# A change to a kernel

A Trainium2 kernel in raw Bass for eight cores. Each change is traced through the code before it is run; then its result is given, and at the end why.

## The inputs

From the reference program:

~~~python
kernel_name = 'mk_hybrid_d1_jaxref_1024_1b0abb'
~~~

The reference program's inputs, by name, type and shape, before any split over the cores:

~~~text
L0_attn_a_x: float32 [8, 2048, 1024]
L0_attn_a_Wq: float32 [1024, 1024]
L0_attn_a_Wk: float32 [1024, 1024]
L0_attn_a_Wv: float32 [1024, 1024]
L0_attn_a_Wo: float32 [1024, 1024]
L0_attn_a_bo: float32 [1024]
L0_attn_a_lambda_q1: float32 [64]
L0_attn_a_lambda_k1: float32 [64]
L0_attn_a_lambda_q2: float32 [64]
L0_attn_a_lambda_k2: float32 [64]
L0_attn_a_delta_gain: float32 [8]
L0_attn_a_cos_head_delta: float32 [8]
L0_attn_a_cos_logit_scale_raw: float32 []
L0_attn_a_subln_weight: float32 [128]
L0_attn_b_W_qkv: float32 [1024, 3072]
L0_attn_b_W_o: float32 [1024, 1024]
L0_ffn_kernel: float32 [1024, 1024]
L0_ffn_bias: float32 [1024]
L0_ffn_a: float32 [1024, 16]
L0_ffn_b: float32 [16, 1024]
~~~

## The kernel

This version passes the check below. Parts that the changes do not touch are left out, as marked.

~~~python
import contextlib
import math
import numpy as np
import concourse.bass as bass
import concourse.mybir as mybir
from concourse.bass_utils import run_bass_kernel_spmd
F32 = mybir.dt.float32
BF16 = mybir.dt.bfloat16
AX = mybir.AxisListType.X
OP = mybir.AluOpType
AF = mybir.ActivationFunctionType
N_CORES = 8
T = 2048
D = 1024
NCH = 8
QT = 512
NQT = T // QT
HA = 8
HB = 16
LAMBDA_INIT = 0.5
COS_MAX = 15.0
ALPHA = 0.5
RMS_EPS = 1e-5
LN_EPS = 1e-5
COS_EPS = 1e-6
EXPB_SHIFT = -4.0
MAGIC = 12582912.0
QA = 256
NKS = 8
E_RING = 4
G_RING = 3
S_RING = 3
EB_RING = 4
QB_RING = 3
T1_RING = (4, 3)
T2_RING = (2, 1)
VA = 129
VB = 65
NTB = T // 128
NUA = NQT * 2 * HA
NSA = NUA * NKS
def ap_of(t, offset, dims):
    return bass.AP(t.tensor if isinstance(t, bass.AP) else t, offset, dims)
def cols_bc(ap, n):
    return bass.AP(ap.tensor, ap.offset, [list(ap.ap[0]), list(ap.ap[1]), [0, n]])
def rows_bc(ap, n):
    return bass.AP(ap.tensor, ap.offset, [list(ap.ap[0]), [0, n], list(ap.ap[1])])
def col_bc(ap, n):
    return bass.AP(ap.tensor, ap.offset, [list(ap.ap[0]), [0, n]])
def every(ap, first, pitch, n):
    return bass.AP(ap.tensor, ap.offset + first, [list(ap.ap[0]), [pitch, n]])
def rows_of(dram, b, n=128):
    return ap_of(dram, b * n * D, [[D, n], [1, D]])
def blocks_of(ap, n):
    return bass.AP(ap.tensor, ap.offset, [list(ap.ap[0]), [128, n], [1, 128]])
def w_cols(dram, c0, n):
    return ap_of(dram, c0, [[D, 128], [128 * D, NCH], [1, n]])
def split(ap, n):
    m = ap.ap[1][1] // n
    return bass.AP(ap.tensor, ap.offset, [list(ap.ap[0]), [m, n], [1, m]])
def flat(ap):
    return bass.AP(ap.tensor, ap.offset, [list(ap.ap[0]), [1, ap.ap[1][1] * ap.ap[2][1]]])
def pair_of(ap):
    return bass.AP(ap.tensor, ap.offset, [list(ap.ap[0]), [VA, 2], [1, 128]])
def ring(n, i):
    return i % n, 16 * (i // n + 1)
# ... lines 67 to 70 left out
    def qk(kind, t, h):
        nonlocal g
        seq.append(("grp", kind, g, t, h, len(norms)))
        late.append(len(norms))
        norms.append((kind, g, t, h))
        g += 1
        if len(late) > 1:
            seq.append(("norm", late.pop(0)))
    def v(t, hf, tb):
        nonlocal g
        seq.append(("grp", "v", g, t, hf, tb))
        while late:
            seq.append(("norm", late.pop(0)))
        seq.append(("vout", g, t, hf, tb))
        g += 1
# ... lines 86 to 95 left out
        def next_v():
            t, hf, tb = todo.pop(0)
            v(t, hf, tb)
            if pair == 0 and hf == 1 and tb == 3:
                seq.extend(("dturn", 8 + 4 * t + i, g - 1) for i in range(4))
            if pair == 1:
                seq.append(("quant",))
# ... lines 103 to 127 left out
    def __init__(self):
        self.gens, self.calls, self.clock, self.credit, self.out = [], [], 0, 0.0, []
        self.n_ln = NTB
        self.group_bank, self.n_lora = [], 0
        self.banks = []
        self.turned, self.kept = set(), set()
        self.ln_at, self.f_at, self.l_at = {}, {}, {}
        self.made = set()
        self.o_at = {}
        self.turn_steps = 1
    def put(self, *label):
        self.out.append(label)
    def later(self, steps, fn):
        self.calls.append((self.clock + steps, fn))
# ... lines 142 to 145 left out
        for _, fn in due:
# ... lines 147 to 156 left out
    def take_bank(self):
        name, before = self.banks.pop(0)
        j = len(self.group_bank)
        self.group_bank.append((name, before))
        self.banks.append((name, j))
        return j
# ... lines 163 to 176 left out
    def layer_norm(self, b, second, then):
        i = self.n_ln
        self.n_ln += 1
        self.ln_at[b, second] = i
        self.put("ln_ag", b, i)
        def scale():
            self.put("ln_sc", b, i)
            self.later(4, apply)
        def apply():
            self.put("ln_ap", b, i, second)
            then(i)
        self.later(1, scale)
    def turn_ln(self, b, i):
        self.put("ln_turn", b, i)
        self.later(self.turn_steps, lambda: self.turned.add((b, i)))
# ... lines 192 to 216 left out
    def quant(self, pieces):
        for _ in range(pieces):
            self.put("quant")
            yield 0
    def prepare(self, pieces):
        for _ in range(pieces):
            self.put("prep")
            yield 0
# ... lines 225 to 243 left out
    def keep(self, b, i):
        self.put("xn3_st" if b // 4 == 2 else "xs_turn", b, i)
        self.kept.add(b)
# ... lines 247 to 263 left out
    def close(self, g, groups, first):
        e = groups[g - first]
        self.put("p_end", g)
        self.made.add(e)
        if e == ("k", NQT - 1, HA - 1):
            self.put("wo_load", g)
    def after_b(self, t):
        four = range(4 * t, 4 * t + 4)
        for b in four:
            yield from self.out_proj(b, False)
            self.layer_norm(b, "b2", lambda i, b=b: self.turn_ln(b, i))
        for b in four:
            yield from self.ffn(b, "b2", False)
            self.put("out_st", b)
            if b + 4 < NTB:
                self.put("xload", b + 4)
QUANT_PIECES = 71
PREP_PIECES = 34
QUANT_EARLY = 48
def project_order():
    def heads(kind, t):
        return [(kind, t, h) for h in range(HA)]
    def values(t):
        return [("v", t, hf, tb) for hf in range(2) for tb in range(4)]
    ahead = heads("k", 0) + heads("k", 1) + values(0) + heads("q", 0) + heads("q", 1)
    behind = [e for two in zip(values(1), heads("k", 2)) for e in two] + values(2) + heads("q", 2)
    return ahead, behind + heads("k", 3) + values(3) + heads("q", 3)
LAST_PAIR = 8
PACE_B = (4.2, 3, 3, 3.4)
# ... lines 293 to 295 left out
    def step(key, rate, cap):
        p.out = work.setdefault(key, [])
        p.step(rate, cap)
# ... lines 299 to 340 left out
def build_program():
# ... lines 342 to 345 left out
    def dram_in(name, shape):
        di[name] = nc.dram_tensor(name, list(shape), F32, kind="ExternalInput").ap()
# ... lines 348 to 364 left out
    d_out = nc.dram_tensor("out", [T, D], F32, kind="ExternalOutput").ap()
    d_x2t = nc.dram_tensor("x2", [T, D], F32, kind="Internal").ap()
    d_xn3 = nc.dram_tensor("xn3", [T, D], BF16, kind="Internal").ap()
    d_amax = nc.dram_tensor("amax", [128], F32, kind="Internal").ap()
    def sem(name):
        return base.enter_context(nc.semaphore(name))
    def sems(name, n):
        return [sem(f"{name}{i}") for i in range(n)]
    def sb(name, shape, dtype, stack=None):
        return (stack or base).enter_context(nc.sbuf_tensor(name, list(shape), dtype))
    def ps(name, stack, cols=QT):
        return stack.enter_context(nc.psum_tensor(name, [128, cols], F32))
    K = sb("K", (128, HA, T), BF16)
    V = sb("V", (128, 16, HB * VB), BF16)
    Q = sb("Q", (128, HA, T), BF16)
    wq = sb("wq", (128, NCH, D), BF16)
    x = sb("x", (128, 4, D), F32)
    xn = [sb(f"xn{i}", (128, NCH, QT), BF16) for i in range(2)]
    fab = sb("fab", (128, NCH, 16), BF16)
    cst = sb("cst", (128, 8), F32)
    wsc = sb("wsc", (128, 1), F32)
    lam = sb("lam", (128, 1), F32)
    gs = sb("gs", (128, HA), F32)
    cvec = sb("cvec", (128, HA), F32)
    lnc = sb("lnc", (128, HA), F32)
    c1e6 = sb("c1e6", (128, HA), F32)
    qscale = sb("qscale", (128, 2), F32)
    am = sb("am", (128, 160), F32)
    st = sb("st", (128, NTB, 18), F32)
    nident = sb("nident", (128, 128), BF16)
    Qn2 = sb("Qn", (128, 4, 128), BF16)
    Qn = [flat(Qn2[:, 2 * i:2 * i + 2, :]) for i in range(2)]
    lneps, lntiny, mhalf, shiftb, mone = (cst[:, i:i + 1] for i in range(5))
    s1 = contextlib.ExitStack()
    W3 = [sb(f"w3_{n}", (128, NCH, D), BF16, s1) for n in "qkv"]
    blk = sb("c_blk", (128, 128), BF16, s1)
    ident = sb("c_ident", (128, 128), BF16, s1)
    sc = sb("sc", (128, 400), F32, s1)
    sqb = [sb(f"sqb{i}", (128, QT), BF16, s1) for i in range(2)]
    rn = [sb(f"rn{i}", (128, QT), F32, s1) for i in range(2)]
    p1 = contextlib.ExitStack()
    pqk = [ps(f"pqk{i}", p1) for i in range(4)]
    pss = [ps(f"pss{i}", p1) for i in range(2)]
    pT = [ps(f"pT{i}", p1) for i in range(2)]
    p1.close()
    s1.close()
    s2 = contextlib.ExitStack()
    Wo = sb("Wo", (128, NCH, D), BF16, s2)
    fbb = sb("fbb", (128, D), BF16, s2)
    sel = sb("sel", (128, 128), BF16, s2)
    wkb0 = sb("wkb0", (128, NCH, D // 2), BF16, s2)
    lora = [sb(f"lora{i}", (128, 128), BF16, s2) for i in range(2)]
    s2a = contextlib.ExitStack()
    E = [sb(f"E{i}", (128, 2, 2, QA), BF16, s2a) for i in range(E_RING)]
    Sx = [sb(f"Sx{i}", (128, 2, 2 * QA), F32, s2a) for i in range(S_RING)]
    Gt = [sb(f"Gt{i}", (128, 2 * QA), BF16, s2a) for i in range(G_RING)]
    Yt = [sb(f"Yt{i}", (128, 2, 2 * VA), F32, s2a) for i in range(2)]
    z = sb("z", (128, 2, 128), F32, s2a)
    zz = sb("zz", (128, 2, 128), F32, s2a)
    yt = [sb(f"yt{i}", (128, 2, 128), BF16, s2a) for i in range(3)]
    cu = [sb(f"cu{i}", (128, 12), F32, s2a) for i in range(2)]
    s2a.close()
    qb = [sb(f"qb{i}", (128, QT), BF16, s2) for i in range(QB_RING)]
    qp = [sb(f"qp{i}", (128, QT), BF16, s2) for i in range(QB_RING)]
    perm = nident
    wvb = sb("wvb", (128, NCH, D), BF16, s2)
    Q0 = sb("Q0", (128, HA, QT), BF16, s2)
    ytb = [sb(f"ytb{i}", (128, 4, 128), BF16, s2) for i in range(2)] + [Qn2]
    tri = sb("c_tri", (128, 128), BF16, s2)
    rb = [sb(f"rb{i}", (128, 8), F32, s2) for i in range(2)]
    p2 = contextlib.ExitStack()
    pL = [ps(f"pL{i}", p2) for i in range(4)]
    pD = ps("pD", p2)
    pY = [ps(f"pY{i}", p2) for i in range(2)]
    pB = ps("pB", p2)
    p2.close()
    pS = [base.enter_context(nc.psum_tensor(f"pS{i}", [128, 2, QT], F32)) for i in range(2)]
    pBc = ps("pBc", base)
    pYb = [ps(f"pYb{i}", base) for i in range(2)]
    pBb = ps("pBb", base)
    bank_of = {"pB": pB[:, :], "pBb": pBb[:, :], "pBc": pBc[:, :]}
    for k in range(4):
        bank_of[f"pS{k}"] = pS[k // 2][:, k % 2, :]
    xm = [ap_of(xn[1][:, :, :], xn[1][:, :, :].offset + 1024 * i,
                [list(xn[1][:, :, :].ap[0]), [1, D]]) for i in range(4)]
    xnT = xn[0]
    Vb = V[:, :, :]
    Vf = V[:, :, :].bitcast(F32)
    def late_v(first):
        return ap_of(Vf, 8 * HB * VB // 2 + first, [list(Vf.ap[0]), [1, QT]])
    def q_tile(t):
        return Q[:, :, QT * t:QT * (t + 1)]
    EB = [xn[1][:, 2 * i:2 * i + 2, :] for i in range(EB_RING)]
    xb2 = [wvb[:, i, :] for i in range(4)]
    wk2 = [wkb0[:, :, :], q_tile(2)]
    wo2 = wk2
    xs = [q_tile(0), q_tile(1), K[:, :, QT * 3:QT * 4], xn[0][:, :, :]]
    Q2 = [Q0[:, :, :], q_tile(0), q_tile(1), q_tile(3)]
    cosb = [late_v(1024 * t) for t in range(2)] + [x[:, t, 0:QT] for t in range(2)]
    sinb = [late_v(1024 * t + QT) for t in range(2)] + [x[:, t, QT:2 * QT] for t in range(2)]
    early = [late_v(2048 + QT * i) for i in range(4)]
    late_ro = [x[:, 2 + i // 2, QT * (i % 2):QT * (i % 2 + 1)] for i in range(4)]
    Kf = K[:, :, :].bitcast(F32)
    def t1_of(n, t):
        return split(early[n % 4] if t < 2 else late_ro[n % 3], 2)
    def t2_of(n, t):
        return Kf[:, 4 + 2 * (n % 2):6 + 2 * (n % 2), QT:QT + QT // 2] if t < 2 else split(late_ro[3], 2)
    def heads_of_v(b, pitch, n, h0, nh):
        ap = V[:, b, :]
        return bass.AP(ap.tensor, ap.offset + pitch * h0, [list(ap.ap[0]), [pitch, nh], [1, n]])
    seq1, norms, n_grp1 = order_one()
    blocks = [(t, c, j) for t in range(NQT) for c in range(HB // 2) for j in range(4 * t + 4)]
    NB = len(blocks)
# ... lines 478 to 488 left out
    def turned(g):
        n = qk_no[groups2[g]]
        return pYb[n % 2][:, :] if g < len(ahead) else qp[n % QB_RING][:, :]
    def bank2(g):
        if g < len(ahead):
            return bank_of[f"pS{g % 4}"]
        return (pBb, pBc)[g % 2][:, :]
    def qa_unit(u):
        t, qs, h = u // (2 * HA), u // HA % 2, u % HA
        return h, slice(QT * t + QA * qs, QT * t + QA * (qs + 1))
    def on_pe(s):
        return s % 2 == 1
    def q_lo(t, j):
        return max(0, 128 * j - QT * t)
    def ln_rows(second, b):
        if second == "a2":
            return xm[b % 2]
        if second == "a3":
            return xm[2 + b % 2]
        return xb2[b % 4]
    d_x, d_w = sems("d_x", 4), sems("d_w", 6)
    d_c, d_sc, d_fa, d_fk, d_am = (sem(n) for n in ("d_c", "d_sc", "d_fa", "d_fk", "d_am"))
    d_nid, d_tri, d_wo = sem("d_nid"), sem("d_tri"), sem("d_wo")
    d_t1, d_yn, d_xt, d_x3 = sems("d_t1", 4), sems("d_yn", 4), sems("d_xt", 4), sems("d_x3", 4)
    d_x2, d_xs, d_yb, d_xb, d_out_s = (sems(n, 4) for n in ("d_x2", "d_xs", "d_yb", "d_xb", "d_out"))
    consts, ln_ag, ln_rs, ln_ap = (sem(n) for n in ("consts", "ln_ag", "ln_rs", "ln_ap"))
    turn_a, turn_v, t_act, t_ve = (sem(n) for n in ("turn_a", "turn_v", "t_act", "t_ve"))
    grp, evac, sq, ss, lnd, rs = (sem(n) for n in ("grp", "evac", "sq", "ss", "lnd", "rs"))
    sc_v, sc_a, lnc_a = sem("sc_v"), sem("sc_a"), sem("lnc_a")
    v_own, p_own = sem("v_own"), sem("p_own")
    qz, qz_r = sem("qz"), sem("qz_r")
    nid_v, z_po, wo_v, rows_v = (sem(n) for n in ("nid_v", "z_po", "wo_v", "rows_v"))
    qn, s_d, s_g, s_l, s_s, s_a, s_p, s_e, s_y = (
        sem(n) for n in ("qn", "s_d", "s_g", "s_l", "s_s", "s_a", "s_p", "s_e", "s_y"))
    yev, zz_po, rms_v, yt_po = (sem(n) for n in ("yev", "zz_po", "rms_v", "yt_po"))
    bg_mm, bg_ev = sem("bg_mm"), sem("bg_ev")
    g3, qb_a, p_ev, ro_w, ro_po = (sem(n) for n in ("g3", "qb_a", "p_ev", "ro_w", "ro_po"))
    pm3, d_perm, d_cs, d_qp = sem("pm3"), sem("d_perm"), sems("d_cs", 4), sems("d_qp", QB_RING)
    def qp_landed(n):
        return 64 * len(range(n, n_pm - 1, -QB_RING))
    vone, wo_po = sem("vone"), sem("wo_po")
    b_s, b_e, b_m, b_y, b_n, b_yt = (sem(n) for n in ("b_s", "b_e", "b_m", "b_y", "b_n", "b_yt"))
    def x_landed(b, stage):
        return 16 * (b // 4 + 1) + {"one": 0, "a": 64, "b": 128}[stage]
    def tensor_program(pe):
        def wait_turned(t):
            if t < 2:
                pe.wait_ge(t_act, 4 * t + 4)
                pe.wait_ge(t_ve, 4 * t + 4)
            else:
                for i in range(4):
                    pe.wait_ge(d_t1[i], 16 * (t - 1))
# ... lines 541 to 543 left out
        for e in seq1:
            if e[0] == "turn":
                b = e[1]
                pe.wait_ge(ln_ap, b + 1)
                for k in range(2):
                    if b:
                        pe.wait_ge((t_act, t_ve)[k], b)
                    for c in range(4):
                        col = 128 * (4 * k + c)
                        m = pe.matmul(pT[k][:, 128 * c:128 * (c + 1)], wq[:, b % 8, col:col + 128],
                                      ident[:, :], start=True, stop=True)
                    m.then_inc((turn_a, turn_v)[k], 1)
            elif e[0] == "grp":
# ... lines 557 to 559 left out
                i_w = {"q": 0, "k": 2, "v": 4}[kind] + (p if kind == "v" else p // 4)
                if i_w not in seen_w:
                    seen_w.add(i_w)
                    pe.wait_ge(d_w[i_w], 16)
                if t not in seen_t:
                    seen_t.add(t)
                    wait_turned(t)
                for c in range(NCH):
# ... lines 568 to 574 left out
            elif e[0] == "norm":
# ... lines 576 to 579 left out
                pe.matmul(pss[n % 2][:, :], blk[:, :], sqb[n % 2][:, :], start=True,
                          stop=True).then_inc(ss, 1)
        def background(label):
            kind = label[0]
# ... lines 584 to 591 left out
            def wait_bank():
                if before == "tanh":
                    pe.wait_ge(s_g, NSA)
                elif before == "exp":
                    pe.wait_ge(b_e, NB)
                elif before == "proj":
                    pe.wait_ge(p_ev, len(groups2))
                elif before is not None:
                    pe.wait_ge(bg_ev, before + 1)
# ... lines 601 to 623 left out
            elif kind == "o_bias":
                _, b, hf, _ = label
                if b == 0 and hf == 0:
                    pe.wait_ge(z_po, 1)
                    pe.wait_ge(d_fk, 160)
                pe.matmul(bank, sel[:, :], fbb[:, 512 * hf:512 * (hf + 1)], start=False,
                          stop=True).then_inc(bg_mm, 1)
            elif kind == "l_mm":
                _, b, c, _ = label
                if c == 0:
                    if b == 0 and not second:
                        pe.wait_ge(qz, 8)
                    if second:
# ... lines 637 to 642 left out
                if c == NCH - 1:
                    m.then_inc(bg_mm, 1)
            elif kind == "f_mm":
                _, b, hf, c, _ = label
                if c == 0:
                    wait_bank()
                pe.matmul(bank, xnT[:, c, 128 * (b % 4):128 * (b % 4 + 1)],
                          wq[:, c, 512 * hf:512 * (hf + 1)], start=c == 0, stop=False)
            else:
                _, b, hf, _ = label
                k, jl = l_at["b" if second else "a", b]
                pe.wait_ge(bg_ev, jl + 1)
                pe.matmul(bank, lora[k % 2][:, :], fbb[:, 512 * hf:512 * (hf + 1)], start=False,
                          stop=True).then_inc(bg_mm, 1)
        def step_l(s):
            h, qsl = qa_unit(s // NKS)
            if s >= 2:
                pe.wait_ge(s_s, s - 1)
                if on_pe(s):
                    pe.wait_ge(s_p, (s - 2) // 2 + 1)
            for jj in range(2):
                j = 2 * (s % NKS) + jj
                js, cs = slice(128 * j, 128 * (j + 1)), slice(QA * jj, QA * (jj + 1))
                pe.matmul(pL[2 * (s % 2)][:, cs], K[0:64, h, js], Q[0:64, h, qsl], start=True,
                          stop=True, tile_position=(0, 0))
                m = pe.matmul(pL[2 * (s % 2) + 1][:, cs], K[64:128, h, js], Q[64:128, h, qsl],
                              start=jj == 0 or not on_pe(s), stop=not on_pe(s),
                              tile_position=(64, 0), skip_group_check=on_pe(s))
            m.then_inc(s_l, 1)
        def step_a(s):
            pe.wait_ge(s_g, s + 1)
            pe.matmul(pL[2 * (s % 2) + 1][:, :], nident[:, :], Gt[s % G_RING][:, :], start=False,
                      stop=True, skip_group_check=True).then_inc(s_a, 1)
        def step_d(s):
            u = s // NKS
            h, _ = qa_unit(u)
            if s:
                pe.wait_ge(s_g, s)
            if s % NKS == 0:
                pe.wait_ge(qn, u + 1)
            for jj in range(2):
                j = 2 * (s % NKS) + jj
                m = pe.matmul(pD[:, QA * jj:QA * (jj + 1)], K[:, h, 128 * j:128 * (j + 1)],
                              Qn[u % 2], start=True, stop=True)
            m.then_inc(s_d, 1)
        def step_y(s):
            u, k = s // NKS, s % NKS
            h, _ = qa_unit(u)
            pe.wait_ge(s_e, s + 1)
            if k == 0 and u:
                pe.wait_ge(yev, 2 * u)
            for jj in range(2):
                for sg in range(2):
                    for b in range(2):
                        m = pe.matmul(pY[sg][:, VA * b:VA * (b + 1)],
                                      E[s % E_RING][:, sg, jj, 128 * b:128 * (b + 1)],
                                      V[:, 2 * k + jj, VA * h:VA * (h + 1)],
                                      start=k == 0 and jj == 0 and b == 0,
                                      stop=k == NKS - 1 and jj == 1, skip_group_check=True)
            m.then_inc(s_y, 1)
        in_b = [0]
        pe.wait_ge(evac, n_grp1)
        pe.wait_ge(d_fa, 16)
        pe.wait_ge(nid_v, 1)
        for s in range(-3, NSA + NKS):
            u, k = (s - NKS) // NKS, s % NKS
            if u < 0 or k == 0 or k >= 3:
                if 0 <= s - 1 < NSA:
                    step_y(s - 1)
# ... lines 712 to 717 left out
            if 0 <= s + 2 < NSA:
                step_l(s + 2)
            if 0 <= s + 1 < NSA and on_pe(s + 1):
                step_a(s + 1)
            for label in work.get(("a", s), ()):
                background(label)
        def project(g, c0, c1):
            e = groups2[g]
            kind, t = e[0], e[1]
            if c0 == 0:
                if g < 4:
                    pe.wait_ge(s_e, NSA)
                elif g < len(ahead):
                    pe.wait_ge(p_ev, g - 3)
# ... lines 732 to 758 left out
        def exchange(g):
# ... lines 760 to 768 left out
            else:
                pe.wait_ge(ro_w, n - 1)
            pe.matmul(turned(g), perm[:, :], qb[n % QB_RING][:, :], start=True, stop=True).then_inc(pm3, 1)
        for g in range(len(ahead)):
            project(g, 0, NCH)
# ... lines 774 to 782 left out
        def step_bs(s):
# ... lines 784 to 794 left out
            pe.matmul(pS[s % 2][:, 1, q0:QT], K[64:128, c, js], Q2[t][64:128, c, qsl], start=True,
                      stop=True, tile_position=(64, 0)).then_inc(b_s, 1)
        masked = [0]
        def step_by(s):
# ... lines 799 to 801 left out
            pe.wait_ge(b_e, s + 1)
            if 128 * j >= QT * t:
                masked[0] += 1
                pe.wait_ge(b_m, masked[0])
            for b in range(q_lo(t, j) // 128, 4):
# ... lines 807 to 811 left out
                for hd in range(2):
                    h = 2 * c + hd
                    c0 = 130 * (b % 2) + VB * hd
                    m = pe.matmul(pYb[k][:, c0:c0 + VB], e[:, hd, 128 * b:128 * (b + 1)],
                                  V[:, j, VB * h:VB * (h + 1)],
                                  start=j == 0 and b % 2 == 0 and hd == 0, stop=j == 4 * t + b,
                                  skip_group_check=True)
            m.then_inc(b_y, 1)
        in_b[0] = 1
        pe.wait_ge(ro_w, qk_no["q", 0, HA - 1] + 1)
        pe.wait_ge(vone, 1)
        for s in range(-2, NB + 5):
            first = s >= 2 and s - 2 < NB and blocks[s - 2][2] == 0
            if 0 <= s - 2 < NB and not first:
                step_by(s - 2)
            for label in work.get(("b", s), ()):
                background(label)
            if 0 <= s + 2 < NB:
                step_bs(s + 2)
            if first:
                step_by(s - 2)
        for i in range(n_late["end_b"]):
            for label in work["end_b", i]:
                background(label)
    def vector_program(ve):
        own = [0]
        def mark(inst):
            inst.then_inc(v_own, 1)
            own[0] += 1
        ve.memset(bass.AP(Vb.tensor, Vb.offset + 128, [list(Vb.ap[0]), [HB * VB, 16], [VA, HA]]), 1.0)
        ve.memset(lneps, LN_EPS)
        ve.memset(lntiny, 1e-30)
        ve.memset(mhalf, -0.5)
        ve.memset(shiftb, EXPB_SHIFT)
        ve.memset(mone, -1.0).then_inc(consts, 1)
        def ln_stats(b, hf):
            mark(ve.bn_stats(st[:, b, 6 * hf:6 * hf + 6], x[:, b % 4, 512 * hf:512 * (hf + 1)]))
        def ln_aggr(b):
            ve.wait_ge(v_own, own[0])
            ve.bn_aggr(st[:, b, 12:14], st[:, b, 0:12]).then_inc(ln_ag, 1)
        def quantize():
            for _ in range(8):
                yield
            for hf in range(2):
                ve.wait_ge(d_fk, 16 * (hf + 1))
                for i in range(4):
                    m = ve.reduce_max(am[:, 4 * hf + i:4 * hf + i + 1], x[:, i, :], AX,
                                      apply_absolute_value=True)
                    if hf == 0 and i == 3:
                        m.then_inc(qz_r, 1)
# ... lines 862 to 878 left out
            for hf in (1, 0):
# ... lines 880 to 883 left out
                for i in range(4):
                    mark(ve.tensor_scalar(x[:, i, :], x[:, i, :], qscale[:, 1:2], MAGIC, OP.mult, OP.add))
                    yield
                    ve.wait_ge(v_own, own[0])
# ... lines 888 to 895 left out
        def scalars():
# ... lines 897 to 908 left out
            ve.tensor_scalar(sc[:, 280:288], sc[:, 256:264], sc[:, 272:273], None,
                             OP.subtract).then_inc(sc_v, 1)
            ve.wait_ge(sc_a, 1)
            mark(ve.scalar_tensor_tensor(lam[:, :], sc[:, 290:291], LAMBDA_INIT, sc[:, 291:292], OP.add,
# ... lines 913 to 924 left out
        for e in seq1:
# ... lines 926 to 931 left out
            elif e[0] == "apply":
# ... lines 933 to 937 left out
                ve.tensor_scalar(wq[:, b % 8, :], x[:, b % 4, :], st[:, b, 12:13], st[:, b, 14:15],
                                 OP.subtract, OP.mult).then_inc(ln_ap, 1)
            elif e[0] == "turn":
                b = e[1]
# ... lines 942 to 955 left out
            elif e[0] == "vout":
                _, g, t, hf, tb = e
                ve.wait_ge(grp, g + 1)
                ve.tensor_copy(heads_of_v(4 * t + tb, VA, 128, 4 * hf, 4),
                               split(pqk[g % 4][:, :], 4)).then_inc(evac, 1)
        def prepare():
            for hf in range(2):
# ... lines 963 to 983 left out
            ve.wait_ge(v_own, own[0])
            ve.tensor_tensor(fbb[64:65, :], x[64:65, 0, :], fbb[64:65, :], OP.subtract).then_inc(rows_v, 1)
            yield
            yield
        prep = prepare()
        def background(label):
# ... lines 990 to 998 left out
            elif kind in ("o_add", "o_stat", "l_cp", "f_add", "f_stat"):
# ... lines 1000 to 1002 left out
                if kind in ("o_add", "f_add"):
                    cols = slice(512 * label[2], 512 * (label[2] + 1))
                    ve.wait_ge(bg_mm, j + 1)
                    if kind == "o_add":
                        if label[2] == 0:
                            ve.wait_ge(d_x[b % 4], x_landed(b, stage))
                        ve.tensor_tensor(x[:, b % 4, cols], bank, x[:, b % 4, cols],
                                         OP.add).then_inc(bg_ev, 1)
                    else:
                        ve.scalar_tensor_tensor(x[:, b % 4, cols], bank, qscale[:, 0:1],
                                                x[:, b % 4, cols], OP.mult, OP.add).then_inc(bg_ev, 1)
                elif kind == "l_cp":
                    k, _ = l_at[stage, b]
# ... lines 1016 to 1022 left out
            elif kind == "ln_ap":
# ... lines 1024 to 1032 left out
                        ve.wait_ge(d_fk, 160)
                    else:
                        ve.wait_ge(d_x3[(b - 2) % 4], 16 * ((b - 2) // 4 + 1))
                elif b >= 4:
                    ve.wait_ge(d_xb[b % 4], 16 * (b // 4))
                else:
                    ve.wait_ge(g3, len(groups2))
                ve.tensor_scalar(ln_rows(second, b), x[:, b % 4, :], st[:, b, 12:13], st[:, b, 15:16],
                                 OP.subtract, OP.mult).then_inc(ln_ap, 1)
        def step_s(s):
            ve.wait_ge(s_l, s + 1)
            ve.wait_ge(s_g, s + 1)
            if s >= S_RING:
                ve.wait_ge(s_e, s - S_RING + 1)
            sx, gt = Sx[s % S_RING], Gt[s % G_RING]
            m = ve.tensor_tensor(sx[:, 0, :], pL[2 * (s % 2)][:, :], gt[:, :], OP.add)
            if not on_pe(s):
                m = ve.tensor_tensor(sx[:, 1, :], pL[2 * (s % 2) + 1][:, :], gt[:, :], OP.subtract)
            m.then_inc(s_s, 1)
        def y_out(u, sg):
            if sg == 0:
                ve.wait_ge(s_y, NKS * (u + 1))
                if u >= 2:
                    ve.wait_ge(yt_po, u - 1)
            ve.tensor_copy(Yt[u % 2][:, sg, :], pY[sg][:, 0:2 * VA]).then_inc(yev, 1)
        def y_rms(u):
            ve.wait_ge(zz_po, u + 1)
            ve.reduce_sum(cu[u % 2][:, 6:8], zz[:, :, :], AX).then_inc(rms_v, 1)
        in_b = [0]
        ve.wait_ge(d_nid, 16)
        ve.tensor_scalar(nident[:, :], nident[:, :], -1.0, None, OP.mult).then_inc(nid_v, 1)
        for s in range(-3, NSA + NKS):
            u, k = (s - NKS) // NKS, s % NKS
            if u >= 0 and k == 1:
                y_out(u, 1)
# ... lines 1068 to 1075 left out
        def project(g):
            e = groups2[g]
            t = e[1]
            if e[0] == "v":
# ... lines 1080 to 1082 left out
                ve.tensor_copy(heads_of_v(4 * t + e[3], VB, 64, 8 * e[2], 8),
                               split(bank2(g), 8)).then_inc(p_ev, 1)
                return
            n = qk_no[e]
# ... lines 1087 to 1093 left out
            ve.wait_ge(d_cs[t], 32)
            ve.tensor_tensor(t1_of(n, t), split(bank2(g), 2), split(cosb[t], 2), OP.mult).then_inc(p_ev, 1)
        def turn_sines(g):
            e = groups2[g]
# ... lines 1098 to 1106 left out
            if n >= ring_t2:
                ve.wait_ge(ro_po, n - ring_t2 + 1)
            ve.tensor_tensor(t2_of(n, t), split(turned(g), 2), split(sinb[t], 2), OP.mult).then_inc(ro_w, 1)
        ve.wait_ge(s_y, NSA)
        for g in range(len(ahead)):
            project(g)
# ... lines 1113 to 1123 left out
        def mask(s):
            t, c, j = blocks[s]
            q0 = q_lo(t, j)
            e = EB[s % EB_RING]
            ve.wait_ge(b_e, s + 1)
            ve.tensor_tensor(e[:, :, q0:q0 + 128], e[:, :, q0:q0 + 128], rows_bc(tri[:, :], 2),
                             OP.mult).then_inc(b_m, 1)
        def norm_b(i, s):
            ve.wait_ge(b_y, s + 1)
            if i >= 3:
                ve.wait_ge(d_yb[(i - 3) % 4], 16 * ((i - 3) // 4 + 1))
            for k in range(2):
                y = pYb[k][:, 0:4 * VB]
                mark(ve.reciprocal(rb[i % 2][:, 4 * k:4 * k + 4], every(y, 64, VB, 4)))
                ve.wait_ge(v_own, own[0])
                ve.tensor_tensor(split(flat(ytb[i % 3][:, 2 * k:2 * k + 2, :]), 4),
                                 bass.AP(y.tensor, y.offset, [list(y.ap[0]), [VB, 4], [1, 64]]),
                                 cols_bc(rb[i % 2][:, 4 * k:4 * k + 4], 64), OP.mult).then_inc(b_n, 1)
# ... lines 1142 to 1153 left out
    def scalar_program(ac):
        ac.wait_ge(consts, 1)
        ac.preload_act_table_set("natural_log_exp_and_others")
        for e in seq1:
# ... lines 1158 to 1162 left out
            elif e[0] == "scalars":
                ac.preload_act_table_set("exp_and_others")
                ac.wait_ge(sc_v, 1)
                ac.activation(sc[:, 290:292], sc[:, 270:272], AF.Exp)
                ac.activation(sc[:, 300:308], sc[:, 280:288], AF.Tanh)
                ac.activation(sc[:, 308:309], sc[:, 264:265], AF.Exp, scale=-1.0).then_inc(sc_a, 1)
                ac.wait_ge(sc_v, 2)
                ac.preload_act_table_set("natural_log_exp_and_others")
                ac.activation(lnc[:, :], cvec[:, :], AF.Ln, bias=lntiny).then_inc(lnc_a, 1)
                ac.wait_ge(lnc_a, 1)
            elif e[0] == "grp" and e[1] != "v":
# ... lines 1174 to 1178 left out
            elif e[0] == "norm":
# ... lines 1180 to 1182 left out
                if n >= 2:
                    ac.wait_ge(evac, norms[n - 2][1] + 1)
                ac.activation(rn[n % 2][:, :], pss[n % 2][:, :], AF.Ln, bias=lntiny).then_inc(lnd, 1)
                ac.wait_ge(lnd, n + 1)
                if kind == "q":
                    ac.activation(rn[n % 2][:, :], rn[n % 2][:, :], AF.Exp, scale=-0.5,
                                  bias=lnc[:, h:h + 1]).then_inc(rs, 1)
                else:
                    ac.activation(rn[n % 2][:, :], rn[n % 2][:, :], AF.Exp, scale=-0.5).then_inc(rs, 1)
        ac.wait_ge(evac, n_grp1)
        ac.preload_act_table_set("exp_and_others")
        for s in range(-3, NSA):
            r = s + 2
            if 0 <= r < NSA:
                ac.wait_ge(s_d, r + 1)
                if r >= G_RING:
                    ac.wait_ge(s_s, r - G_RING + 1)
                    if on_pe(r - G_RING):
                        ac.wait_ge(s_a, (r - G_RING) // 2 + 1)
                ac.activation(Gt[r % G_RING][:, :], pD[:, :], AF.Tanh).then_inc(s_g, 1)
            if s < 0:
                continue
            e = E[s % E_RING]
            if s >= E_RING:
                ac.wait_ge(s_y, s - E_RING + 1)
            if on_pe(s):
                ac.wait_ge(s_a, s // 2 + 1)
                ac.activation(e[:, 1, :, :], pL[2 * (s % 2) + 1][:, :], AF.Exp).then_inc(s_p, 1)
                ac.wait_ge(s_s, s + 1)
                ac.activation(e[:, 0, :, :], Sx[s % S_RING][:, 0, :], AF.Exp).then_inc(s_e, 1)
            else:
                ac.wait_ge(s_s, s + 1)
                ac.activation(e[:, :, :, :], Sx[s % S_RING][:, :, :], AF.Exp).then_inc(s_e, 1)
        def project(g):
            e = groups2[g]
            if e[0] == "v":
                return
            n = qk_no[e]
            ac.wait_ge(g3, g + 1)
            if n >= QB_RING:
                if n - QB_RING < n_pm:
                    ac.wait_ge(pm3, n - QB_RING + 1)
                else:
                    ac.wait_ge(d_qp[n % QB_RING], qp_landed(n - QB_RING))
            ac.activation(qb[n % QB_RING][:, :], bank2(g), AF.Copy).then_inc(qb_a, 1)
        ac.wait_ge(s_y, NSA)
        for g in range(len(ahead)):
            project(g)
# ... lines 1231 to 1233 left out
        for s in range(NB):
# ... lines 1235 to 1239 left out
            else:
                ac.wait_ge((d_xt, d_x3)[s // 2][2 + s % 2], 64)
            ac.activation(EB[s % EB_RING][:, :, q0:QT], pS[s % 2][:, :, q0:QT], AF.Exp, scale=0.125,
                          bias=EXPB_SHIFT).then_inc(b_e, 1)
            for label in work.get(("b", s), ()):
                if label[0] == "p_ev":
                    project(label[1])
    def gpsimd_program(po):
        own = [0]
        def done(inst):
            inst.then_inc(p_own, 1)
            own[0] += 1
            po.wait_ge(p_own, own[0])
        po.dma_start(out=blk[:, :], in_=di["blk"]).then_inc(d_c, 16)
        po.dma_start(out=ident[:, :], in_=di["ident"]).then_inc(d_c, 16)
# ... lines 1255 to 1258 left out
        po.dma_start(out=fab[:, :, :], in_=ap_of(di["fa"], 0, [[16, 128], [2048, NCH], [1, 16]])
                     ).then_inc(d_fa, 16)
        po.dma_start(out=nident[:, :], in_=di["ident"]).then_inc(d_nid, 16)
        po.wait_ge(consts, 1)
        for e in seq1:
            if e[0] == "stats":
                b = e[1]
                po.wait_ge(ln_ag, b + 1)
                done(po.tensor_scalar(st[:, b, 14:15], st[:, b, 13:14], LN_EPS, None, OP.add))
                po.tensor_tensor(st[:, b, 14:15], st[:, b, 14:15], mhalf, OP.pow).then_inc(ln_rs, 1)
        in_b = [0]
        def make_qn(u):
            h, qsl = qa_unit(u)
            if u >= 2:
                po.wait_ge(s_d, NKS * (u - 1))
            po.tensor_tensor(Qn[u % 2], Q[:, h, qsl], col_bc(gs[:, h:h + 1], QA),
                             OP.mult).then_inc(qn, 1)
        def y_scale(u):
            y, c = Yt[u % 2], cu[u % 2]
            r1, r2 = (every(y[:, i, :], 128, VA, 2) for i in range(2))
            po.wait_ge(yev, 2 * u + 2)
            if u:
                po.wait_ge(yt_po, u)
            po.tensor_tensor(c[:, 0:2], r2, col_bc(mone, 2), OP.pow)
            done(po.tensor_tensor(c[:, 4:6], r1, r1, OP.mult))
            po.tensor_tensor(c[:, 2:4], r1, c[:, 0:2], OP.mult)
            done(po.tensor_scalar(c[:, 4:6], c[:, 4:6], 128.0 * RMS_EPS, None, OP.mult))
            done(po.tensor_scalar(c[:, 2:4], c[:, 2:4], lam[:, 0:1], None, OP.mult))
            y1, y2 = (pair_of(y[:, sg, :]) for sg in range(2))
            done(po.tensor_tensor(z[:, :, :], y2, cols_bc(c[:, 2:4], 128), OP.mult))
            done(po.tensor_tensor(z[:, :, :], z[:, :, :], y1, OP.add))
            po.tensor_tensor(zz[:, :, :], z[:, :, :], z[:, :, :], OP.mult).then_inc(zz_po, 1)
        def y_rms(u):
            c = cu[u % 2]
            po.wait_ge(rms_v, u + 1)
            done(po.tensor_tensor(c[:, 6:8], c[:, 6:8], c[:, 4:6], OP.add))
            done(po.tensor_tensor(c[:, 8:10], c[:, 6:8], col_bc(mhalf, 2), OP.pow))
            if u >= 3:
                k, v = ring(4, u - 3)
                po.wait_ge(d_yn[k], v)
            po.tensor_tensor(yt[u % 3][:, :, :], z[:, :, :], cols_bc(c[:, 8:10], 128),
                             OP.mult).then_inc(yt_po, 1)
        def background(label):
            kind = label[0]
            if kind == "ln_sc":
                _, b, i = label
                po.wait_ge(ln_ag, i + 1)
                done(po.tensor_scalar(st[:, b, 14:15], st[:, b, 13:14], LN_EPS, None, OP.add))
                po.tensor_tensor(st[:, b, 15:16], st[:, b, 14:15], mhalf, OP.pow).then_inc(ln_rs, 1)
            elif kind == "wk_load":
                po.wait_ge(bg_mm, label[1] + 1)
                po.dma_start(out=q_tile(2), in_=w_cols(di["WkB"], 512, 512)).then_inc(d_w[3], 16)
            elif kind == "wo_load":
                po.wait_ge(g3, k3_last + 1)
                for hf in range(2):
                    po.dma_start(out=wo2[hf], in_=w_cols(di["WoB"], 512 * hf, 512)).then_inc(d_wo, 16)
            elif kind == "p_end":
                add(label[1])
            elif kind == "wq_load":
                po.wait_ge(bg_mm, label[1] + 1)
                for hf in range(2):
                    po.dma_start(out=Wo[:, :, 512 * hf:512 * (hf + 1)],
                                 in_=w_cols(di["WqB"], 512 * hf, 512)).then_inc(d_w[hf], 16)
        po.wait_ge(evac, 3)
        make_qn(0)
        make_qn(1)
        po.wait_ge(evac, n_grp1)
        for ap, val in ((lora[0][0:96, :], 1.0), (lora[0][96:128, :], 0.0), (lora[1][0:96, :], 1.0),
                        (lora[1][96:128, :], 0.0), (sel[0:96, :], 0.0), (sel[96:128, :], 1.0)):
            done(po.memset(ap, val))
        po.memset(fbb[:, :], 0.0).then_inc(z_po, 1)
        po.dma_start(out=wkb0[:, :, :], in_=w_cols(di["WkB"], 0, 512)).then_inc(d_w[2], 16)
        for s in range(-3, NSA + NKS):
            u, k = (s - NKS) // NKS, s % NKS
            if s == NSA:
                po.wait_ge(s_y, NSA)
                po.wait_ge(s_s, NSA)
                po.wait_ge(s_e, NSA)
                po.dma_start(out=perm[:, :], in_=di["perm"]).then_inc(d_perm, 16)
                po.memset(every(Vb, 64, VB, 8 * HB), 1.0).then_inc(vone, 1)
            if u >= 0 and k == 1:
                y_scale(u)
            for label in work.get(("a", s), ()):
                background(label)
            if u >= 0 and k == 4:
                y_rms(u)
            if s == NSA + 5:
                for hf in range(2):
                    po.dma_start(out=wvb[:, :, 512 * hf:512 * (hf + 1)],
                                 in_=w_cols(di["WvB"], 512 * hf, 512)).then_inc(d_w[4 + hf], 16)
            if s >= 0 and k == 5 and s // NKS + 2 < NUA:
                make_qn(s // NKS + 2)
        def add(g):
            e = groups2[g]
            if e[0] == "v":
                return
            kind, t, h = e
            n = qk_no[e]
            if e == ("q", 0, 0):
                for i in range(4):
                    po.wait_ge(d_yn[i], 16 * (NUA // 4))
                po.dma_start(out=tri[:, :], in_=di["tri"]).then_inc(d_tri, 16)
            po.wait_ge(ro_w, n + 1)
            dst = K[:, h, QT * t:QT * (t + 1)] if kind == "k" else Q2[t][:, h, :]
            po.tensor_tensor(split(dst, 2), t1_of(n, t), t2_of(n, t), OP.add).then_inc(ro_po, 1)
            if e == ("q", 1, HA - 1):
                po.wait_ge(ro_po, n + 1)
                po.memset(every(Vb, 8 * HB * VB + 64, VB, 8 * HB), 1.0).then_inc(vone, 1)
        for g in range(len(ahead)):
            if g >= 2:
                add(g - 2)
            for label in work.get(("k", g), ()):
                background(label)
        for g in (len(ahead) - 2, len(ahead) - 1):
            add(g)
        for i in range(n_late["end_k"]):
            for label in work["end_k", i]:
# ... lines 1376 to 1383 left out
    def sync_program(sy):
        def load_x(dram, b):
            sy.dma_start(out=x[:, b % 4, :], in_=rows_of(dram, b)).then_inc(d_x[b % 4], 16)
        def bcast(dst, name, n):
            sy.dma_start(out=dst, in_=ap_of(di[name], 0, [[0, 128], [1, n]])).then_inc(d_sc, 16)
# ... lines 1389 to 1398 left out
        def load_fker(hf):
            sy.dma_start(out=x[:, :, :], in_=ap_of(di["fker"], 4 * hf * 128 * D,
                                                   [[D, 128], [128 * D, 4], [1, D]])).then_inc(d_fk, 16)
# ... lines 1402 to 1421 left out
        for e in seq1:
# ... lines 1423 to 1425 left out
            elif e[0] == "dturn":
# ... lines 1427 to 1433 left out
                sy.dma_start(out=xn[t % 2][:, :, 128 * tb:128 * (tb + 1)], in_=wq[:, b % 8, :],
                             transpose=True).then_inc(d_t1[k], 16)
            elif e[0] == "quant":
                next(quant, None)
# ... lines 1438 to 1462 left out
        def background(label):
# ... lines 1464 to 1481 left out
            elif kind == "ln_turn":
# ... lines 1483 to 1490 left out
                sy.dma_start(out=xnT[:, :, 128 * (b % 4):128 * (b % 4 + 1)], in_=src,
                             transpose=True).then_inc(turns[b % 4], 16)
            elif kind == "x2_st":
                sy.wait_ge(bg_ev, f_at["a", b, 1] + 1)
# ... lines 1495 to 1497 left out
            elif kind == "xs_turn":
# ... lines 1499 to 1503 left out
                sy.dma_start(out=xs[b // 4][:, :, 128 * (b % 4):128 * (b % 4 + 1)], in_=ln_rows("a3", b),
                             transpose=True).then_inc(d_x3[b % 4], 16)
                sy.wait_ge(d_x2[b % 4], 16 * (b // 4 + 1))
            elif kind == "p_ev":
# ... lines 1508 to 1519 left out
        def load_rope(t):
            for dst, name in ((cosb[t], "cosb"), (sinb[t], "sinbs")):
                sy.dma_start(out=dst, in_=ap_of(di[name], QT * t, [[T, 128], [1, QT]])).then_inc(d_cs[t], 16)
        for s in range(-3, NSA + NKS):
            u, k = (s - NKS) // NKS, s % NKS
            if s == NSA:
                sy.wait_ge(s_y, NSA)
                load_rope(0)
                load_rope(1)
            for label in work.get(("a", s), ()):
                background(label)
            if u >= 0 and k == 6:
# ... lines 1532 to 1537 left out
                sy.dma_start(out=blocks_of(Q[:, h, qsl], 2),
                             in_=ap_of(y, y.offset, [list(y.ap[0]), [1, QA]]),
                             transpose=True).then_inc(d_yn[i], 16)
        def load_xs(i):
            sy.wait_ge(d_x3[i], 48)
            sy.dma_start(out=xs[2][:, :, 128 * i:128 * (i + 1)], in_=rows_of(d_xn3, 8 + i),
                         transpose=True).then_inc(d_xs[i], 16)
        def swap(g):
            e = groups2[g]
            if e[0] == "v":
                return
            n = qk_no[e]
            k = n % QB_RING
            sy.wait_ge(qb_a, n + 1)
            if n - QB_RING >= n_pm:
                sy.wait_ge(ro_w, n - QB_RING + 1)
            for r in range(0, 128, 32):
                sy.dma_start(out=qp[k][r:r + 32, :], in_=qb[k][r ^ 32:(r ^ 32) + 32, :]).then_inc(d_qp[k], 16)
# ... lines 1556 to 1568 left out
        for s in range(-2, NB + 5):
            if 0 <= s - 2 < NB:
                t, c, j = blocks[s - 2]
                if j == 4 * t + 3:
# ... lines 1573 to 1577 left out
                    sy.dma_start(out=blocks_of(Q2[t][:, c, :], 4),
                                 in_=flat(ytb[i % 3][:, :, :]), transpose=True).then_inc(d_yb[k], 16)
            for label in work.get(("b", s), ()):
                background(label)
# ... lines 1582 to 1594 left out
def _host_prep(inputs):
    f = np.float32
    def rows(w):
        return np.ascontiguousarray(w.reshape(NCH, 128, D))
    x = np.asarray(inputs["L0_attn_a_x"], f)
# ... lines 1600 to 1624 left out
    com["cosb"] = np.ascontiguousarray(np.tile(cos_, (4, 1)))
    sin_block = np.concatenate([-sin_, sin_], axis=0)
    com["sinbs"] = np.ascontiguousarray(np.tile(sin_block, (2, 1)))
# ... lines 1628 to 1640 left out
def kernel(**inputs):
    in_maps = _host_prep(inputs)
    nc = build_program()
    res = run_bass_kernel_spmd(nc, in_maps, core_ids=list(range(N_CORES)))
    outs = []
    for i in range(N_CORES):
        o = np.asarray(res.results[i]["out"])
        outs.append(o.reshape(T, D))
    return np.ascontiguousarray(np.stack(outs)).astype(np.float32)
~~~

## The check

Each version is built for the chip and then run in the instruction-level simulator with its race detector on. The run must end, and the outputs must be finite and agree with the reference within bounds. A version can fail by a data race, a semaphore race, a deadlock, NaN or inf, wrong values, a read of memory that it has not written, or a refusal by the build. The simulator fills memory that was never written with NaN and refuses most reads of bytes that still belong to an earlier tile.

## Change 1, to the kernel above

~~~diff
--- before.py
+++ after.py
@@ -394,7 +394,7 @@
     nident = sb("nident", (128, 128), BF16)
     Qn2 = sb("Qn", (128, 4, 128), BF16)
     Qn = [flat(Qn2[:, 2 * i:2 * i + 2, :]) for i in range(2)]
-    lneps, lntiny, mhalf, shiftb, mone = (cst[:, i:i + 1] for i in range(5))
+    lneps, lntiny, mhalf, shiftb, mone, upper, lower = (cst[:, i:i + 1] for i in range(7))
     s1 = contextlib.ExitStack()
     W3 = [sb(f"w3_{n}", (128, NCH, D), BF16, s1) for n in "qkv"]
     blk = sb("c_blk", (128, 128), BF16, s1)
@@ -423,6 +423,7 @@
     zz = sb("zz", (128, 2, 128), F32, s2a)
     yt = [sb(f"yt{i}", (128, 2, 128), BF16, s2a) for i in range(3)]
     cu = [sb(f"cu{i}", (128, 12), F32, s2a) for i in range(2)]
+    Qz = [sb(f"Qz{i}", (128, 2, QA), BF16, s2a) for i in range(2)]
     s2a.close()
     qb = [sb(f"qb{i}", (128, QT), BF16, s2) for i in range(QB_RING)]
     qp = [sb(f"qp{i}", (128, QT), BF16, s2) for i in range(QB_RING)]
@@ -433,7 +434,7 @@
     tri = sb("c_tri", (128, 128), BF16, s2)
     rb = [sb(f"rb{i}", (128, 8), F32, s2) for i in range(2)]
     p2 = contextlib.ExitStack()
-    pL = [ps(f"pL{i}", p2) for i in range(4)]
+    pL = [p2.enter_context(nc.psum_tensor(f"pL{i}", [128, 2, QT], F32)) for i in range(2)]
     pD = ps("pD", p2)
     pY = [ps(f"pY{i}", p2) for i in range(2)]
     pB = ps("pB", p2)
@@ -518,8 +519,8 @@
     v_own, p_own = sem("v_own"), sem("p_own")
     qz, qz_r = sem("qz"), sem("qz_r")
     nid_v, z_po, wo_v, rows_v = (sem(n) for n in ("nid_v", "z_po", "wo_v", "rows_v"))
-    qn, s_d, s_g, s_l, s_s, s_a, s_p, s_e, s_y = (
-        sem(n) for n in ("qn", "s_d", "s_g", "s_l", "s_s", "s_a", "s_p", "s_e", "s_y"))
+    qn, qw, s_d, s_g, s_l, s_s, s_a, s_p, s_e, s_y = (
+        sem(n) for n in ("qn", "qw", "s_d", "s_g", "s_l", "s_s", "s_a", "s_p", "s_e", "s_y"))
     yev, zz_po, rms_v, yt_po = (sem(n) for n in ("yev", "zz_po", "rms_v", "yt_po"))
     bg_mm, bg_ev = sem("bg_mm"), sem("bg_ev")
     g3, qb_a, p_ev, ro_w, ro_po = (sem(n) for n in ("g3", "qb_a", "p_ev", "ro_w", "ro_po"))
@@ -655,24 +656,26 @@
                 pe.matmul(bank, lora[k % 2][:, :], fbb[:, 512 * hf:512 * (hf + 1)], start=False,
                           stop=True).then_inc(bg_mm, 1)
         def step_l(s):
-            h, qsl = qa_unit(s // NKS)
+            h, _ = qa_unit(s // NKS)
             if s >= 2:
                 pe.wait_ge(s_s, s - 1)
                 if on_pe(s):
                     pe.wait_ge(s_p, (s - 2) // 2 + 1)
+            if s % NKS == 0:
+                pe.wait_ge(qw, s // NKS + 1)
             for jj in range(2):
                 j = 2 * (s % NKS) + jj
-                js, cs = slice(128 * j, 128 * (j + 1)), slice(QA * jj, QA * (jj + 1))
-                pe.matmul(pL[2 * (s % 2)][:, cs], K[0:64, h, js], Q[0:64, h, qsl], start=True,
-                          stop=True, tile_position=(0, 0))
-                m = pe.matmul(pL[2 * (s % 2) + 1][:, cs], K[64:128, h, js], Q[64:128, h, qsl],
-                              start=jj == 0 or not on_pe(s), stop=not on_pe(s),
-                              tile_position=(64, 0), skip_group_check=on_pe(s))
+                m = pe.matmul(pL[s % 2][:, jj, :], K[:, h, 128 * j:128 * (j + 1)],
+                              flat(Qz[s // NKS % 2][:, :, :]), start=True, stop=not on_pe(s),
+                              skip_group_check=on_pe(s))
             m.then_inc(s_l, 1)
         def step_a(s):
             pe.wait_ge(s_g, s + 1)
-            pe.matmul(pL[2 * (s % 2) + 1][:, :], nident[:, :], Gt[s % G_RING][:, :], start=False,
-                      stop=True, skip_group_check=True).then_inc(s_a, 1)
+            for jj in range(2):
+                m = pe.matmul(pL[s % 2][:, jj, QA:2 * QA], nident[:, :],
+                              Gt[s % G_RING][:, QA * jj:QA * (jj + 1)], start=False, stop=True,
+                              skip_group_check=True)
+            m.then_inc(s_a, 1)
         def step_d(s):
             u = s // NKS
             h, _ = qa_unit(u)
@@ -839,6 +842,9 @@
             inst.then_inc(v_own, 1)
             own[0] += 1
         ve.memset(bass.AP(Vb.tensor, Vb.offset + 128, [list(Vb.ap[0]), [HB * VB, 16], [VA, HA]]), 1.0)
+        for rows, val in ((slice(0, 64), 1.0), (slice(64, 128), 0.0)):
+            ve.memset(cst[rows, 5:6], val)
+            ve.memset(cst[rows, 6:7], 1.0 - val)
         ve.memset(lneps, LN_EPS)
         ve.memset(lntiny, 1e-30)
         ve.memset(mhalf, -0.5)
@@ -1045,9 +1051,10 @@
             if s >= S_RING:
                 ve.wait_ge(s_e, s - S_RING + 1)
             sx, gt = Sx[s % S_RING], Gt[s % G_RING]
-            m = ve.tensor_tensor(sx[:, 0, :], pL[2 * (s % 2)][:, :], gt[:, :], OP.add)
+            m = ve.tensor_tensor(split(sx[:, 0, :], 2), pL[s % 2][:, :, 0:QA], split(gt[:, :], 2), OP.add)
             if not on_pe(s):
-                m = ve.tensor_tensor(sx[:, 1, :], pL[2 * (s % 2) + 1][:, :], gt[:, :], OP.subtract)
+                m = ve.tensor_tensor(split(sx[:, 1, :], 2), pL[s % 2][:, :, QA:2 * QA],
+                                     split(gt[:, :], 2), OP.subtract)
             m.then_inc(s_s, 1)
         def y_out(u, sg):
             if sg == 0:
@@ -1207,7 +1214,7 @@
                 ac.wait_ge(s_y, s - E_RING + 1)
             if on_pe(s):
                 ac.wait_ge(s_a, s // 2 + 1)
-                ac.activation(e[:, 1, :, :], pL[2 * (s % 2) + 1][:, :], AF.Exp).then_inc(s_p, 1)
+                ac.activation(e[:, 1, :, :], pL[s % 2][:, :, QA:2 * QA], AF.Exp).then_inc(s_p, 1)
                 ac.wait_ge(s_s, s + 1)
                 ac.activation(e[:, 0, :, :], Sx[s % S_RING][:, 0, :], AF.Exp).then_inc(s_e, 1)
             else:
@@ -1273,6 +1280,12 @@
                 po.wait_ge(s_d, NKS * (u - 1))
             po.tensor_tensor(Qn[u % 2], Q[:, h, qsl], col_bc(gs[:, h:h + 1], QA),
                              OP.mult).then_inc(qn, 1)
+        def make_qw(u):
+            h, qsl = qa_unit(u)
+            if u >= 2:
+                po.wait_ge(s_l, NKS * (u - 1))
+            po.tensor_tensor(Qz[u % 2][:, 0, :], Q[:, h, qsl], col_bc(upper, QA), OP.mult)
+            po.tensor_tensor(Qz[u % 2][:, 1, :], Q[:, h, qsl], col_bc(lower, QA), OP.mult).then_inc(qw, 1)
         def y_scale(u):
             y, c = Yt[u % 2], cu[u % 2]
             r1, r2 = (every(y[:, i, :], 128, VA, 2) for i in range(2))
@@ -1323,6 +1336,8 @@
         make_qn(0)
         make_qn(1)
         po.wait_ge(evac, n_grp1)
+        make_qw(0)
+        make_qw(1)
         for ap, val in ((lora[0][0:96, :], 1.0), (lora[0][96:128, :], 0.0), (lora[1][0:96, :], 1.0),
                         (lora[1][96:128, :], 0.0), (sel[0:96, :], 0.0), (sel[96:128, :], 1.0)):
             done(po.memset(ap, val))
@@ -1348,6 +1363,7 @@
                                  in_=w_cols(di["WvB"], 512 * hf, 512)).then_inc(d_w[4 + hf], 16)
             if s >= 0 and k == 5 and s // NKS + 2 < NUA:
                 make_qn(s // NKS + 2)
+                make_qw(s // NKS + 2)
         def add(g):
             e = groups2[g]
             if e[0] == "v":
~~~

### Trace

1. The hunks in order.
 - `cst` gets two more named columns, 5 and 6 (`upper`, `lower`).
 - `Qz0`, `Qz1` are new in `s2a`, 1024 B per partition each.
 - `pL` goes from four one-bank tensors to two `[128, 2, 512]` F32 tensors of two banks.
 - Semaphore `qw` is new.
 - `step_l` issues one full-height matmul per `jj` into bank `pL[s % 2][:, jj, :]`, and waits on `qw`.
 - `step_a` issues two matmuls, one per `jj`, into columns `QA:2*QA`.
 - VectorE fills columns 5 and 6 of `cst`.
 - `step_s` and the ScalarE odd-step Exp read half a bank from each of two banks.
 - `make_qw` is new on Pool: two calls up front, then one per unit.

2. `cst` is 8 wide, so indices 5 and 6 exist. The four memsets stand before `ve.memset(mone, -1.0).then_inc(consts, 1)`, and Pool runs `po.wait_ge(consts, 1)` before anything else that uses them. `upper` is 1 on partitions 0–63 and 0 on 64–127, `lower` the reverse. The values are there in time.

3. Does SBUF still fit? `s2a` before: E 8192, Sx 12288, Gt 3072, Yt 4128, z 1024, zz 1024, yt 1536, cu 96, together 31360. With Qz it is 33408. The later group in that place: qb 3072, qp 3072, wvb 16384, Q0 8192, ytb 2048, tri 256, rb 64, together 33088. The peak rises by 320 B. Under both lie Wo 16384, fbb 2048, sel 256, wkb0 8192, lora 512, together 27392. The base: K 32768, V 33280, Q 32768, wq, x and xn 16384 each, fab 256, small columns 180, am 640, st 1152, nident 256, Qn 1024, together 151476 at most. The sum is 212276 against about 212,800 (about 208 KiB). About 500 B remain; rounding of the few small tensors to 32 B costs near 110 B. It fits.

4. Does Qz now share bytes with something live? In `s2a`-relative bytes Qz covers 31360–33408, which meets ytb0's end, ytb1, tri and rb. `tri` is loaded in `add` for `("q", 0, 0)`, after Pool's `po.wait_ge(s_y, NSA)`; `ytb` and `rb` are written by VectorE after `ve.wait_ge(s_y, NSA)`. Each `s_y` follows `s_e`, `s_s` and `s_l`, so every matmul that reads Qz is over. `s1` ends at 57408 and Qz starts at 58752, clear of it.

5. `qw` counting: units 0 and 1 give 1 and 2, and `step_l(8u)` waits for u+1. Reuse of slot u%2 is held by `po.wait_ge(s_l, NKS * (u - 1))`, meaning all of unit u-2's matmuls. Can it deadlock? At Pool trip s = 5, `make_qw(2)` waits `s_l >= 8`; the tensor engine issues `step_l(7)` at its trip 5, needing only `qw >= 1`. For the last unit, 63, called at s = 493, `s_l >= 496` needs units up to 61 only. Unit 2's first need is PE trip 14. No cycle shows in printed lines.

6. The arithmetic of `step_l`: stationary `K[:, h, 128 cols]`, moving 512 columns of Qz; columns 0:256 see only partitions 0–63 of Q, columns 256:512 only 64–127. This gives both logit maps for one `jj`, exactly a bank. `start=True` per bank sets the bits, and `step_a` with `start=False` adds -Gt on columns 256:512 only. Values agree with the old layout. `split` and the 3-D PSUM slices match in shape (2 by 256), and each VectorE instruction has one PSUM operand.

7. Buffer reuse of `pL`: `step_l(s)` waits `s_s >= s-1` and, for odd s, `s_p >= (s-2)//2+1`, so readers of s-2 are done before the overwrite.

8. What about accesses within one odd step? In the old code VectorE read `pL[2 * (s % 2)]` while the tensor engine and ScalarE used `pL[2 * (s % 2) + 1]`: separate banks. Now both maps share banks `pL[1][:, 0, :]` and `pL[1][:, 1, :]`. Take s = 1.
 - VectorE: `ve.wait_ge(s_l, 2)`, `ve.wait_ge(s_g, 2)`, then reads `pL[1][:, :, 0:QA]`, both banks, all partitions.
 - Tensor engine: `pe.wait_ge(s_g, 2)`, then `step_a(1)` writes `pL[1][:, jj, QA:2 * QA]`, the same banks.
 Is there an edge between them? `step_s` has no wait on `s_a`, and `step_a` has none on `s_s` of step 1; earlier tensor waits reach `s_s` only for older steps. Both wait for the same Tanh count, `s_g >= 2`, and nothing keeps them from running together.

9. A second pair sits there: ScalarE waits `s_a >= 1` and reads `pL[1][:, :, QA:2*QA]`, while VectorE's read of `0:QA` in those banks is ordered against it by nothing; `ac.wait_ge(s_s, s + 1)` comes only after that Exp.

10. Do disjoint columns save it? The Trainium skill's PSUM page says that two engines on one bank and quadrant at the same time collide, disjoint columns included and reads against reads included, and that guarding is by bank, not by address. The hardware does not stall. So the disjoint columns do not close this. It recurs at every odd s. On even s no `step_a` runs and ScalarE reads only Sx, so those steps are clean.

11. The other place: columns 0:QA of odd steps never get a `stop=True`; `skip_group_check=on_pe(s)` covers the check, and `last_mm` has no effect on the chip. This one is minor.

12. Weighing: space, counters, values and reuse hold. The fault met first is the unordered VectorE read of `pL[1]` against `step_a(1)`'s write in the same banks, with the ScalarE read next. The forecast is a race report of the PSUM bank kind; the remaining doubt is whether the detector works by bank or by bytes.

Verdict before the run: it fails with a data race (chance of passing: 17 in 100).

### Result

The version failed with a data race.

~~~text
PsumBankConflict: PSUM bank conflict (core 0): PE WRITE(pL1) and the earlier DVE READ(pL1) both use PSUM bank 2, partitions 0-31, and nothing orders them: the earlier instruction is DVE instruction #222 and engine PE is only synchronized with DVE instructions through #221.
Prior Instruction I-17410 : DVE TensorTensor out=[dt.float32@Sx1_set:[[1024, 128], [1, 512]]] in=[dt.float32@pL1_set:[[1024, 128], [512, 2], [1, 256]], dt.bfloat16@Gt1_set:[[512, 128], [1, 512]]] op=AluOpType.add  update:S[s_s]++1
Current Instruction I-1226 :  PE Matmult out=[dt.float32@pL1_set+256:[[1024, 128], [1, 256]]] in=[dt.bfloat16@Gt1_set:[[512, 128], [1, 256]], dt.bfloat16@nident_set:[[128, 128], [1, 128]]] start_tensor_calc=False stop_tensor_calc=True tile_size=(128, 128) tile_position=(0, 0) 
~~~

## Trying a fix

Step 8 found this: DVE #222 is `step_s(1)` reading `pL1` columns 0:256 into `Sx1`. The PE Matmult at `pL1_set+256` is `step_a(1)`, in bank 2, with DVE known only through #221. Waiting on `s_p` also orders step 9's ScalarE read.

~~~diff
--- before.py
+++ after.py
@@ -1051,4 +1051,6 @@
             if s >= S_RING:
                 ve.wait_ge(s_e, s - S_RING + 1)
+            if on_pe(s):
+                ve.wait_ge(s_p, s // 2 + 1)
             sx, gt = Sx[s % S_RING], Gt[s % G_RING]
             m = ve.tensor_tensor(split(sx[:, 0, :], 2), pL[s % 2][:, :, 0:QA], split(gt[:, :], 2), OP.add)
~~~

For odd s, count s//2+1 of `s_p` follows that step's Exp, which follows `s_a`, so the VectorE read comes after both other accesses. That Exp needs no `s_s` of its own step, and `step_a(s)` needs only older ones, so no printed cycle arises. Left-out VectorE and tensor-engine lines could still close one. The even steps stay clean, and space is unchanged. A later fault in the new `Qz` path remains possible, but the trace found none. Chance of passing: 85 in 100.

The patched version passed the check.

The run confirms that making VectorE wait for the ScalarE Exp of an odd step orders all three users of its banks, and that no left-out line closes a cycle; the patched version was not run on a chip. It cures the fault and keeps the change whole. It gives up the overlap of VectorE's odd-step read with `step_a` and that Exp. It is not the only order that would serve: by the printed lines, a wait in `step_a` for that step's `s_s` would put VectorE's read before the tensor engine's write and, through `s_a`, before the ScalarE read. That form was not run. By the rings alone s = 7 fits as well; the instruction number #222 points to s = 1.

## Why change 1 failed

The rule is on the Trainium skill's PSUM page: two engines on one bank and quadrant at once collide, disjoint columns included, with an error, mostly wrong data for a reader, and no stall. The message names one such pair: the tensor engine's write and VectorE's read in bank 2, partitions 0-31, at disjoint columns, with nothing to order them. Before the change the odd step kept its maps in separate banks, so VectorE's read shared none with `step_a` or with the ScalarE Exp, and needed no wait against them. On a chip the fault would show only when the accesses overlap in time; neither version was run on one.

The trace in hindsight. Step 8 decided it, and step 10 supplied the bank rule. The result settles step 12's doubt: for two engines in PSUM the detector goes by bank and partitions, not by bytes.

In step 3 the number "small columns 180" is wrong: `cst`, `wsc`, `lam`, `gs`, `cvec`, `lnc`, `c1e6` and `qscale` take 32 + 4 + 4 + 32 + 32 + 32 + 32 + 8 = 176 B. The base is then 32768 + 33280 + 32768 + 49152 + 256 + 1968 + 256 + 1024 = 151472 and the whole sum 212272, so the conclusion that it fits stands.

The ScalarE pair of step 9 was a second unordered pair, which no run reported. In the patched version `ve.wait_ge(s_p, s // 2 + 1)` orders it too, since `s_p` rises when that Exp is done.

To carry over. When a change repacks PSUM tensors, list for each bank and 32-partition quadrant the engines that touch it, and find what orders each pair of accesses from two different engines; disjoint columns do not replace that order.
